# A change to a kernel

A Trainium2 kernel in raw Bass. Each change is traced through the code before it is run; then its result is given, and at the end why.

## The inputs

From the reference program:

~~~python
kernel_name = 'mk_seq_preln_d1_jaxref_r4_1837bf'
_drawn_inputs = setup_inputs
def setup_inputs(seed: int=0):
    np.random.seed(seed)
    _w = jnp.asarray
    def _L0_attn_setup():
        import jax, jax.numpy as jnp
        import numpy as np
        MAX_WAVELENGTH = 10000.0
        NEG_INF = -1000000000.0
        def apply_rope(x):
            S, D = (x.shape[1], x.shape[-1])
            inv_freq = 1.0 / MAX_WAVELENGTH ** (jnp.arange(0, D, 2, dtype=jnp.float32) / D)
            t = jnp.arange(S, dtype=jnp.float32)[:, None] * inv_freq[None, :]
            emb = jnp.concatenate([t, t], axis=-1)
            cos = jnp.cos(emb)[None, :, None, :].astype(x.dtype)
            sin = jnp.sin(emb)[None, :, None, :].astype(x.dtype)
            x1, x2 = jnp.split(x, 2, axis=-1)
            rotated = jnp.concatenate([-x2, x1], axis=-1)
            return x * cos + rotated * sin
        key = jax.random.key(seed)
        k1, k2, k3 = jax.random.split(key, 3)
        B, S, dim = (2, 512, 256)
        x = jax.random.normal(k1, (B, S, dim), dtype=jnp.float32)
        w_qkv = jax.random.normal(k2, (dim, 3 * dim), dtype=jnp.float32) * dim ** (-0.5)
        w_proj = jax.random.normal(k3, (dim, dim), dtype=jnp.float32) * dim ** (-0.5)
        b_proj = jnp.zeros((dim,), dtype=jnp.float32)
        return {'x': x, 'w_qkv': w_qkv, 'w_proj': w_proj, 'b_proj': b_proj}
    _L0_attn_in = _L0_attn_setup()
    def _L0_ffn_setup():
        import jax, jax.numpy as jnp
        import numpy as np
        INPUT_SIZE = 256
        OUTPUT_SIZE = 256
        key = jax.random.key(seed)
        kx, kt, kp, ktn, kpn = jax.random.split(key, 5)
        x = jax.random.normal(kx, (8, 512, INPUT_SIZE), dtype=jnp.float32)
        theta = jax.random.normal(kt, (INPUT_SIZE, OUTPUT_SIZE), dtype=jnp.float32) * 0.02
        phi = jax.random.normal(kp, (INPUT_SIZE, OUTPUT_SIZE), dtype=jnp.float32) * 0.02
        theta_noise = jax.random.normal(ktn, (INPUT_SIZE, OUTPUT_SIZE), dtype=jnp.float32) * 0.01
        phi_noise = jax.random.normal(kpn, (INPUT_SIZE, OUTPUT_SIZE), dtype=jnp.float32) * 0.01
        return {'x': x, 'theta': theta, 'phi': phi, 'theta_noise': theta_noise, 'phi_noise': phi_noise}
    _L0_ffn_in = _L0_ffn_setup()
    _d = {'L0_attn_x': _L0_attn_in['x'], 'L0_attn_w_qkv': _L0_attn_in['w_qkv'], 'L0_attn_w_proj': _L0_attn_in['w_proj'], 'L0_attn_b_proj': _L0_attn_in['b_proj'], 'L0_ffn_theta': _L0_ffn_in['theta'], 'L0_ffn_phi': _L0_ffn_in['phi'], 'L0_ffn_theta_noise': _L0_ffn_in['theta_noise'], 'L0_ffn_phi_noise': _L0_ffn_in['phi_noise']}
    _x0 = _d['L0_attn_x']
    _d['L0_attn_x'] = jax.random.normal(jax.random.fold_in(jax.random.key(seed), 1), (4, 2048, 256), dtype=_x0.dtype)
    del _x0
    return _d
def setup_inputs(seed=0):
    import zlib
    import numpy as np
    out = dict(_drawn_inputs(seed))
    spreads = {'L0_attn_b_proj': (0.0, 0.1)}
    factors = {'L0_ffn_theta': 8.0, 'L0_ffn_theta_noise': 8.0}
    for name, (base, spread) in spreads.items():
        noise = np.random.default_rng([zlib.crc32(name.encode()), seed]).standard_normal(out[name].shape)
        drawn = base * np.exp(spread * noise) if base else spread * noise
        out[name] = jnp.asarray(drawn.astype(out[name].dtype))
    for name, factor in factors.items():
        out[name] = (out[name] * factor).astype(out[name].dtype)
    return out
~~~

## The kernel

This version passes the check below. Parts that the changes do not touch are left out, as marked.

~~~python
from contextlib import ExitStack
import numpy as np
import concourse.bass as bass
from concourse import mybir
from concourse.alu_op_type import AluOpType as ALU
ACT = mybir.ActivationFunctionType
AX = mybir.AxisListType
F32 = mybir.dt.float32
BF16 = mybir.dt.bfloat16
P = 128
BATCH, SEQ, DIM, HEADS = 4, 2048, 256, 16
HD = DIM // HEADS
HG = 4
GROUPS = HEADS // HG
UNITS = BATCH * GROUPS
PAIRS = UNITS // 2
KT = DIM // P
SPAN = 512
SPANS = SEQ // SPAN
SUB = SPAN // P
TILES = SEQ // P
BLOCKS = BATCH * SPANS
VW = 32
VC = HD + 1
EPS = 1e-5
NEG = -1e30
Q_PARTS = (0, 0, 0, 1, 1, 2)
K_PARTS = (0, 1, 2, 0, 1, 0)
SLOTS = len(Q_PARTS)
SPLIT_ROWS = SLOTS * HD
MAX_PARTS = 3
ROWS = SPLIT_ROWS + MAX_PARTS
STEPS = [(t, j) for t in range(SPANS) for j in range(SUB * (t + 1))]
NSTEP = len(STEPS)
RING = 3
PROBS = 4
VALUES = 2
ROPE_OPS = 7
SPLIT_OPS = 5
STAT_OPS = 9
ROOT_OPS = 5
ANGLE_OPS = 10
LOADS = 2 * SLOTS * 16
def first_column(s):
    t, j = STEPS[s]
    return max(0, P * (j - SUB * t))
def width(s):
    return SPAN - first_column(s)
WORK = [sum(width(i) for i in range(s)) for s in range(NSTEP + 1)]
SPAN_AT = [WORK[STEPS.index((t, 0))] / WORK[NSTEP] for t in range(SPANS)]
def together(j):
    return max(1, SUB // (j + 1)) if j < 2 else 1
def maxima(t):
    out = []
    for j in range(SUB):
        for h in range(HG):
            out += [(SUB * t + j, h, 1, c) for c in range(t)]
            if h % together(j) == together(j) - 1:
                out.append((SUB * t + j, h + 1 - together(j), together(j), t))
    return out
def max_width(tile, c):
    return SPAN if c < tile // SUB else P * (tile % SUB + 1)
MAX_LEAD = 0.56
QK_LEAD = 0.5
X_LEAD = 0.1
V_LEAD = 0.5
SLACK = 0.2
PATIENCE = 0.1
TRIG_AT = 2.0
COARSE = ("max", "turn", "scores")
TURN_COST = 0.1
MAX_FIRST = 0.0
HOLD = 1.0
MAX_SLACK = 0.1
def finish_set(n):
    return n % 2 if n >= BLOCKS - SPANS else 0
def same_set(n):
    before = [m for m in range(n) if finish_set(m) == finish_set(n)]
    return len(before), before[-1] if before else None
def plan():
    jobs, banked = {}, {}
    def job(name, engine, took, at, after=(), lag=None):
        lag = {"PE": 0.2, "ACT": 0.13, "DVE": 0.14, "POOL": 0.17}[engine] if lag is None else lag
        jobs[name] = (engine, took, at, [a for a in after if a in jobs], lag)
    def with_bank(name, last, engine, took, at, after=()):
        banked[name] = ("out", last)
        job(("out", last), engine, took, at, [last, *after])
    order_max = before_max = before_qk = before_score = before_values = None
    def begun(at):
        u = int(at // 1)
        return ("scores", u, max(s for s in range(NSTEP) if WORK[s] <= (at - u) * WORK[NSTEP]), 0)
# ... lines 92 to 108 left out
    for at, kind, u, c in sorted(todo):
        if kind == "x":
            n = u
            unit = GROUPS * (n // SPANS)
            job(("xload", n), "SP", 0.1, at, [("xt", n - 2, 1)], 4.2)
            job(("stats", n), "DVE", 2.1, at, [("xload", n), ("apply", n - 2), begun(at - SLACK)])
            job(("dev", n), "POOL", 2.0, at, [("stats", n), ("apply", n - 1)])
            job(("apply", n), "DVE", 1.4, at, [("dev", n)])
# ... lines 117 to 119 left out
        elif kind == "qk":
# ... lines 121 to 124 left out
                job(("qk", u, c, k), "PE", 0.86, at - HOLD * k, [("out", ("xt", n, k)), before_qk, ("rope", *ago, 1), begun(at - SLACK)])
                before_qk = ("qk", u, c, k)
            with_bank(("qk", u, c, 0), ("qk", u, c, 1), "ACT", 0.5, at, [("rope", *ago, 1)])
            job(("rot", u, c), "SP", 0.3, at, [("out", ("qk", u, c, 1)), ("rope", *ago, 1)], 2.4)
            last = ((i - 1) // SPANS, (i - 1) % SPANS)
            for n in range(ROPE_OPS):
                after = [("out", ("qk", u, c, 1)), ("rope", u, c, n - 1), ("rope", *last, ROPE_OPS - 1)]
# ... lines 132 to 134 left out
                    job(("rope", u, c, n), "DVE", 0.68, at, after)
                else:
                    job(("rope", u, c, n), "POOL", 0.7 if n in (3, 5) else 1.28, at, after)
            job(("keep", u, c), "SP", 0.1, at, [("rope", u, c, ROPE_OPS - 1), ("fetch", *ago)], 2.4)
            job(("fetch", u, c), "SP", 1.0, at, [("keep", u, c), ("scores", u - 2, NSTEP - 1, 1)], 4.0)
        elif kind == "v":
            n = SPANS * (u // 2) + c
            for j in range(SUB):
                job(("v", u, c, j), "PE", 0.43, at - HOLD * (j > 0), [("out", ("xt", n, 1)), ("v", u, c, j - 1), begun(at - SLACK)])
            with_bank(("v", u, c, 0), ("v", u, c, SUB - 1), "ACT", 0.5, at)
        elif kind == "max":
# ... lines 146 to 152 left out
                with_bank(name, name, "DVE", 0.07 + wide / 970, at + step * done / total)
                before_max, done = name, done + wide
            job(("rowmax", u, c), "DVE", 0.25, at, [("out", before_max)])
            job(("split", u, c), "POOL", 1.3, at - 0.2, [("rowmax", u, c)])
            job(("turn", u, c), "PE", 0.1, at - 0.2, [("split", u, c)])
            with_bank(("turn", u, c), ("turn", u, c), "DVE", 0.2, at)
            job(("rows", u, c), "SP", 0.3, at, [("out", ("turn", u, c))], 2.4)
        elif kind == "trig":
            job(("trig",), "SP", 0.6, at, [begun(at - SLACK)], 5.0)
            for n in range(ANGLE_OPS):
                job(("angle", n), "DVE", 1.3, at, [("trig",), ("angle", n - 1)])
            for k in range(KT):
                job(("sin", k), "ACT", 2.0, at, [("angle", ANGLE_OPS - 1), ("sin", k - 1)])
        elif kind == "finish":
            n = u
            unit, t = GROUPS * (n // SPANS) + GROUPS - 1, n % SPANS
            prev = same_set(n)[1]
            free = [("qk", UNITS - 1, SPANS - 1, KT - 1), ("v", PAIRS - 1, SPANS - 1, SUB - 1)] if finish_set(n) else []
            job(("den", n), "SP", 0.1, at, [("store", unit, t), ("keepinv", prev), ("den", n - 1), begun(at - SLACK)], 2.2)
            job(("heads", n), "SP", 0.2, at, [("store", unit, t), ("wave", prev, SUB - 1), ("sin", KT - 1), ("heads", n - 1), *free], 2.5)
            job(("x3", n), "SP", 0.1, at, [("final", prev), ("x3", n - 1), begun(at - SLACK), *free], 4.2)
            job(("bias", n), "POOL", 1.3, at, [("x3", n), ("bias", n - 1)])
            job(("invert", n), "DVE", 0.5, at, [("den", n), ("invert", n - 1)])
            job(("keepinv", n), "SP", 0.1, at, [("invert", n), ("keepinv", n - 1)], 2.2)
            job(("inverse", n), "SP", 0.2, at, [("keepinv", n), ("add", prev), ("inverse", n - 1), *free], 2.5)
            job(("scale", n), "DVE", 1.25, at, [("heads", n), ("inverse", n), ("scale", n - 1)])
            for a in range(2):
                job(("proj", n, a), "PE", 8 * 4 * DIM / 2 / 2400, at + 0.1, [("scale", n), ("proj", n, a - 1), ("proj", n - 1, 1)])
# ... lines 181 to 192 left out
                    job(("power", n, j // 2), "POOL", 1.35, at + 0.2 + 0.05 * j, [("out", ("wave", n, j)), ("power", n - 1, 1)])
            job(("modulus", n), "ACT", 3.5, at + 0.4, [("power", n, 1), ("modulus", n - 1)])
            job(("add", n), "POOL", 2.5, at + 0.4, [("modulus", n), ("add", n - 1)])
            job(("final", n), "SP", 0.1, at + 0.4, [("add", n), ("final", n - 1)], 3.0)
        else:
            t = c
            for j in range(SUB * (t + 1)):
# ... lines 200 to 217 left out
                         ("out", ("v", u // 2, t, SUB - 1))])
                    before_values = ("values", u, first)
            job(("lift", u, t), "ACT", 0.6, at - 0.1, [before_values])
            job(("store", u, t), "SP", 0.1, at, [("lift", u, t)], 2.4)
    left = {name: len(j[3]) for name, j in jobs.items()}
    follow, ready_at = {}, {}
    for name, j in jobs.items():
# ... lines 225 to 228 left out
    free = dict.fromkeys(engines, 0.0)
    out = {e: [] for e in engines}
    ends, line = {}, {"ACT": [], "DVE": []}
    held, bank, prior = [None] * RING, {}, {}
    exact = None
    for name, n in left.items():
        if n == 0:
            ready_at[name] = 0.0
            ready[jobs[name][0]].append(name)
    def choice(e):
        found = []
        for name in ready[e]:
            at = ready_at[name]
            if name in banked:
                if all(o and o not in ends for o in held):
                    continue
                at = max(at, min(ends.get(o, 0.0) for o in held if not o or o in ends))
            if name[0] == "out" and line[e][0] != name:
                continue
            change = e == "PE" and exact == (name[0] in COARSE)
            found.append((max(at, free[e]) + TURN_COST * change, jobs[name][2], name))
        if not found:
            return None
        soon = min(found)[0] + PATIENCE
        return min((f for f in found if f[0] <= soon), key=lambda f: f[1])
    while any(ready.values()):
        start, _, name, e = min((*c, e) for e in engines if (c := choice(e)))
        _, took, _, _, lag = jobs[name]
        if e == "PE":
            exact = name[0] not in COARSE
        ready[e].remove(name)
        out[e].append(name)
        free[e] = start + took
# ... lines 262 to 277 left out
ORDER, BANK, PRIOR, READER, ENDS = plan()
NUMBER = {}
for _e in ("ACT", "DVE"):
    NUMBER |= {item: n for n, item in enumerate(name for name in ORDER["PE"] if READER.get(name) == _e)}
def layer_kernel(nc, x, w_qk, w_v, w_proj, b_proj, theta, phi, theta_noise, phi_noise, cosines, sines,
# ... lines 283 to 288 left out
    with ExitStack() as ctx:
        def sb(name, shape, dt=F32):
            return ctx.enter_context(nc.sbuf_tensor(name, shape, dt))
        def sem(name):
            return ctx.enter_context(nc.semaphore(name))
        banks = ctx.enter_context(nc.psum_tensor("banks", [P, 8, 512], F32))
# ... lines 295 to 298 left out
        stack_q = [sb(f"stack_q{n}", [P, SPANS, HG, SPAN], BF16) for n in range(2)]
        stack_k = [sb(f"stack_k{n}", [P, SPANS, HG, SPAN], BF16) for n in range(2)]
        v_one = [sb(f"v_one{n}", [P, TILES, 2 * HG, VC]) for n in range(2)]
        probs = sb("probs", [P, PROBS, HG, SPAN])
        wqk = sb("wqk", [P, GROUPS, KT, P])
# ... lines 304 to 306 left out
        rot = sb("rot", [P, 2, SPAN])
# ... lines 308 to 327 left out
        cos_t = sb("cos_t", [P, SEQ])
        sin_t = sb("sin_t", [P, SEQ])
        wave = sb("wave", [P, KT, 2 * DIM])
# ... lines 331 to 350 left out
        scores_pair = [banks[:, 0:2, :], banks[:, 2:4, :]]
        ring = psum[4:4 + RING]
        out_bank = psum[7]
        s_wqk = sem("query_key_weights_loaded")
        s_wv = sem("value_weights_loaded")
        s_tables = sem("rotation_tables_loaded")
        s_corner = sem("diagonal_mask_loaded")
        s_ones = sem("ones_loaded")
        s_trig_in = sem("trig_loaded")
# ... lines 360 to 386 left out
        s_fetch = [sem(f"slots_loaded{n}") for n in range(2)]
# ... lines 388 to 398 left out
        s_emptied = {"ACT": sem("bank_emptied_by_scalar"), "DVE": sem("bank_emptied_by_vector")}
        def filled(engine, item):
            engine.wait_ge(s_filled[READER[item]], NUMBER[item] + 1)
        def emptied(engine, item):
            engine.wait_ge(s_emptied[READER[item]], NUMBER[item] + 1)
        def rope(engine, ops, u, c, n):
            i = SPANS * u + c
            span = slice(c * SPAN, (c + 1) * SPAN)
            if ROPE_OPS * i + n:
                engine.wait_ge(s_rope, ROPE_OPS * i + n)
            if n == 0:
                emptied(engine, ("qk", u, c, 1))
                if i == 0:
                    engine.wait_ge(s_tables, 32)
                ins = ops.tensor_tensor(turned[:, :], raw[:, i % 2, :], cos_t[:, span], ALU.mult)
            elif n == 1:
                engine.wait_ge(s_rot[i % 2], 64 * (i // 2 + 1))
                ins = ops.tensor_tensor(crossed[:, :], rot[:, i % 2, :], sin_t[:, span], ALU.mult)
            elif n == 2:
                ins = ops.tensor_tensor(turned[:, :], turned[:, :], crossed[:, :], ALU.add)
            elif n == 3:
                if i >= 2:
                    engine.wait_ge(s_keep[i % 2], 16 * (i // 2))
                ins = ops.tensor_copy(parts[:, i % 2, 0, :], turned[:, :])
            elif n == 4:
# ... lines 424 to 429 left out
        with nc.Block() as block:
            @block.sync
            def _(sp):
                def load_block(n):
                    if n >= 2:
                        filled(sp, ("xt", n - 2, KT - 1))
                    sp.dma_start(xin[:, n % 2, :, :], x_v[n]).then_inc(s_xin[n % 2], 16)
                def swap_halves(u, c):
                    i = SPANS * u + c
                    emptied(sp, ("qk", u, c, 1))
                    if i >= 2:
                        sp.wait_ge(s_rope, ROPE_OPS * (i - 2) + 2)
                    for at in range(0, P, P // 2):
                        for own, other in ((at, at + 32), (at + 32, at)):
                            sp.dma_start(rot[own:own + 32, i % 2, :], raw[other:other + 32, i % 2, :]).then_inc(s_rot[i % 2], 16)
                def keep_parts(u, c):
                    i = SPANS * u + c
                    sp.wait_ge(s_rope, ROPE_OPS * (i + 1))
                    if i >= 2:
                        sp.wait_ge(s_fetch[i % 2], LOADS * (i // 2))
                    sp.dma_start(split[i % 2].rearrange("m r n -> r m n"), parts[:, i % 2, :, :]).then_inc(s_keep[i % 2], 16)
                def fetch_slots(u, c):
                    i = SPANS * u + c
                    sp.wait_ge(s_keep[i % 2], 16 * (i // 2 + 1))
                    if u >= 2:
                        sp.wait_ge(s_scores, 2 * NSTEP * (u - 1))
                    for side, (tile, which) in enumerate(((stack_q, Q_PARTS), (stack_k, K_PARTS))):
                        for slot, part in enumerate(which):
                            rows = split[i % 2, part, side * P // 2:(side + 1) * P // 2, :]
                            sp.dma_start(tile[u % 2][slot * HD:(slot + 1) * HD, c, :, :],
                                         rows.rearrange("(d h) n -> d h n", h=HG)).then_inc(s_fetch[i % 2], 16)
                def lay_rows(u, t):
                    i = SPANS * u + t
                    emptied(sp, ("turn", u, t))
                    if u >= 2:
                        sp.wait_ge(s_scores, 2 * NSTEP * (u - 1))
                    count = HG * SUB
                    for m in range(MAX_PARTS):
                        to = stack_q[u % 2][SPLIT_ROWS + m:SPLIT_ROWS + m + 1, t, :, :]
                        sp.dma_start(to.rearrange("m h (j n) -> m (h j) n", j=SUB),
                                     max_t[m * count:(m + 1) * count, i % 2, :]).then_inc(s_rows[i % 2], 16)
                def store_sums(u, t):
                    i = SPANS * u + t
                    sp.wait_ge(s_lift, i + 1)
                    sp.dma_start(sums_v[(u // GROUPS) * SPANS + t, u % GROUPS, :, :], o_raw[:, i % 2, :]).then_inc(s_ostore[i % 2], 16)
                def load_late():
                    for src, dst, half in ((theta, trig_a, 0), (phi, trig_a, 1), (theta_noise, trig_b, 0), (phi_noise, trig_b, 1)):
                        view = dst.rearrange("p (k s n) -> p k s n", k=KT, s=2)[:, :, half, :]
                        sp.dma_start(view, src.rearrange("(k p) n -> p k n", p=P)).then_inc(s_trig_in, 16)
                    sp.dma_start(wproj[:, :, :], w_proj.rearrange("(k p) n -> p k n", p=P)).then_inc(s_late, 16)
                    sp.dma_start(bias[:, :], b_proj.rearrange("(a n) -> a n", a=1).to_broadcast([P, DIM])).then_inc(s_late, 16)
                def sums_stored(n):
                    i = SPANS * (GROUPS * (n // SPANS) + GROUPS - 1) + n % SPANS
                    sp.wait_ge(s_ostore[i % 2], 16 * (i // 2 + 1))
                def take_late(n):
                    if finish_set(n):
                        filled(sp, ("qk", UNITS - 1, SPANS - 1, KT - 1))
                        filled(sp, ("v", PAIRS - 1, SPANS - 1, SUB - 1))
                def load_denominators(n):
                    f, (count, prev) = finish_set(n), same_set(n)
                    sums_stored(n)
                    if count:
                        sp.wait_ge(s_keepinv[f], 16 * count)
                    rows = sums_by_head[n, :, HD, :].rearrange("r (a s) -> r a s", a=P // HEADS)
                    sp.dma_start(denominators[:, f, :], rows).then_inc(s_den[f], 16)
                def keep_inverses(n):
                    f = finish_set(n)
                    sp.wait_ge(s_inverted, n + 1)
                    sp.dma_start(inverse_v[n].rearrange("r (a s) -> r a s", a=P // HEADS), denominators[:, f, :]).then_inc(s_keepinv[f], 16)
                def load_heads(n):
                    f, (count, prev) = finish_set(n), same_set(n)
                    sums_stored(n)
                    if n == 0:
                        sp.wait_ge(s_sin, KT)
                    if prev is not None:
                        filled(sp, ("wave", prev, SUB - 1))
                    take_late(n)
                    for k in range(KT):
                        heads = slice(k * HEADS // KT, (k + 1) * HEADS // KT)
                        sp.dma_start(heads_t[f][:, k, :], sums_by_head[n, heads, 0:HD, :]).then_inc(s_heads[f], 16)
                def load_inverses(n):
                    f, (count, prev) = finish_set(n), same_set(n)
                    sp.wait_ge(s_keepinv[f], 16 * (count + 1))
                    if n == 0:
                        sp.wait_ge(s_sin, KT)
                    if prev is not None:
                        sp.wait_ge(s_add, prev + 1)
                    take_late(n)
                    for k in range(KT):
                        heads = slice(k * HEADS // KT, (k + 1) * HEADS // KT)
                        rows = inverse_v[n, heads, :].unsqueeze(1).to_broadcast([HEADS // KT, HD, SPAN])
                        sp.dma_start(inverse3[f][:, k, :], rows).then_inc(s_invload[f], 16)
                def load_block3(n):
                    f, (count, prev) = finish_set(n), same_set(n)
                    if count:
                        sp.wait_ge(s_out[f], 16 * count)
                    take_late(n)
                    sp.dma_start(mid[f][:, :, :], x_v[n]).then_inc(s_x3[f], 16)
                def store_block(n):
                    f = finish_set(n)
                    sp.wait_ge(s_add, n + 1)
                    sp.dma_start(out_v[n], mid[f][:, :, :]).then_inc(s_out[f], 16)
                load_block(0)
                sp.dma_start(ident[:, :], identity).then_inc(s_ident, 16)
                sp.dma_start(wqk[:, :, :, :], w_qk.rearrange("g p k n -> p g k n")).then_inc(s_wqk, 16)
                load_block(1)
                sp.dma_start(wv[:, :, :], w_v.rearrange("(k p) n -> p k n", p=P)).then_inc(s_wv, 16)
                for name in ORDER["SP"]:
                    kind = name[0]
                    if kind == "xload" and name[1] >= 2:
                        load_block(name[1])
# ... lines 541 to 567 left out
            def _(pe):
                def bank_of(item):
                    if PRIOR[item] is not None:
                        emptied(pe, PRIOR[item])
                    return ring[BANK[item]]
                def turn_block(n, k):
                    pe.wait_ge(s_xn, n + 1)
                    bank = bank_of(("xt", n, k))
                    for j in range(SUB):
                        mm = nc.tensor.transpose(bank[:, j * P:(j + 1) * P], xin[:, n % 2, j, k * P:(k + 1) * P], ident[:, :])
                    mm.then_inc(s_filled["ACT"], 1)
                def turn_block3(n, k):
                    pe.wait_ge(s_xn3, n + 1)
                    bank = bank_of(("xt3", n, k))
                    for j in range(SUB):
                        mm = nc.tensor.transpose(bank[:, j * P:(j + 1) * P], normed3[finish_set(n)][:, j, k * P:(k + 1) * P], ident[:, :])
                    mm.then_inc(s_filled["ACT"], 1)
                def project_out(n, a):
                    pe.wait_ge(s_scaled, n + 1)
                    if n == 0:
                        pe.wait_ge(s_late, 32)
                    bank = bank_of(("proj", n, a))
                    for j in range(2):
                        at = (2 * a + j) * P
                        for k in range(KT):
                            mm = nc.tensor.matmul(bank[:, j * DIM:(j + 1) * DIM], heads_t[finish_set(n)][:, k, at:at + P], wproj[:, k, :],
                                                  start=(k == 0), stop=(k == KT - 1))
                    mm.then_inc(s_filled["DVE"], 1)
                def waves(n, j):
                    emptied(pe, ("xt3", n, KT - 1))
                    if n == 0:
                        pe.wait_ge(s_sin, KT)
                    bank = bank_of(("wave", n, j))
                    for k in range(KT):
                        mm = nc.tensor.matmul(bank, turned3[finish_set(n)][:, k, j * P:(j + 1) * P], wave[:, k, :], start=(k == 0), stop=(k == KT - 1))
                    mm.then_inc(s_filled["ACT"], 1)
                def project(u, c, k):
                    item = ("qk", u, c, 1)
                    n = SPANS * (u // GROUPS) + c
                    emptied(pe, ("xt", n, k))
                    if k == 0:
                        bank_of(item)
                    mm = nc.tensor.matmul(ring[BANK[item]], wqk[:, u % GROUPS, k, :], x_t[:, k, c * SPAN:(c + 1) * SPAN],
                                          start=(k == 0), stop=(k == KT - 1), skip_group_check=True)
                    if k == KT - 1:
                        mm.then_inc(s_filled["ACT"], 1)
                def project_values(q, c, j):
# ... lines 615 to 617 left out
                        emptied(pe, ("xt", n, 0))
                        emptied(pe, ("xt", n, 1))
                        bank_of(item)
                    at = c * SPAN + j * P
                    for k in range(KT):
                        mm = nc.tensor.matmul(ring[BANK[item]][:, j * P:(j + 1) * P], x_t[:, k, at:at + P],
                                              wv[:, k, (q % 2) * P:(q % 2 + 1) * P], start=(k == 0), stop=(k == KT - 1))
                    if j == SUB - 1:
                        mm.then_inc(s_filled["ACT"], 1)
                def maximum_scores(u, tile, h, count, c):
                    t, j = tile // SUB, tile % SUB
                    i = SPANS * u + t
                    if j == 0 and c == 0 and (h == 0 or t == 0):
                        pe.wait_ge(s_fetch[i % 2], LOADS * (i // 2 + 1))
                    bank = bank_of(("max", u, tile, h, count, c))
                    wide = max_width(tile, c)
# ... lines 634 to 640 left out
                def turn_maximum(u, t):
                    i = SPANS * u + t
                    pe.wait_ge(s_split, SPLIT_OPS * (i + 1))
                    bank = bank_of(("turn", u, t)).bitcast(BF16)
                    nc.tensor.transpose(bank[0:MAX_PARTS * HG * SUB, 0:P], max_parts[:, i % 2, :, :].rearrange("p m r -> p (m r)"),
                                        ident_bf[:, :]).then_inc(s_filled["DVE"], 1)
                def scores(u, s, pair):
                    t, j = STEPS[s]
                    g = NSTEP * u + s
                    w0 = first_column(s)
                    if j == 0 and pair == 0:
                        i = SPANS * u + t
                        pe.wait_ge(s_rows[i % 2], 16 * MAX_PARTS * (i // 2 + 1))
                    if g > 0:
                        pe.wait_ge(s_exp, 2 * (g - 1) + pair + 1)
                    for h in (2 * pair, 2 * pair + 1):
                        mm = nc.tensor.matmul(scores_bank[h][:, w0:SPAN], stack_k[u % 2][0:ROWS, j // SUB, h, (j % SUB) * P:(j % SUB + 1) * P],
                                              stack_q[u % 2][0:ROWS, t, h, w0:SPAN], start=True, stop=True)
                    mm.then_inc(s_scores, 1)
                def values(u, s):
                    t, j = STEPS[s]
                    g = NSTEP * u + s
                    w0 = first_column(s)
                    pe.wait_ge(s_exp, 2 * g + 2)
                    if j >= SUB * t:
                        pe.wait_ge(s_masked, (SUB * SPANS) * u + j + 1)
                    if j == 0:
                        if SPANS * u + t:
                            pe.wait_ge(s_lift, SPANS * u + t)
                        emptied(pe, ("v", u // 2, t, SUB - 1))
                    for h in range(HG):
                        mm = nc.tensor.matmul(out_bank[VW * h:VW * h + VC, w0:SPAN], v_one[u // 2 % 2][:, j, HG * (u % 2) + h, :],
                                              probs[:, g % PROBS, h, w0:SPAN], start=(j == 0), stop=(j == SUB * (t + 1) - 1))
                    mm.then_inc(s_av, 1)
                pe.wait_ge(s_ident, 16)
                pe.wait_ge(s_pool_setup, 5)
                pe.wait_ge(s_clear, 1)
                pe.wait_ge(s_wqk, 16)
                pe.wait_ge(s_wv, 16)
                pe.wait_ge(s_ones, 32)
                for name in ORDER["PE"]:
                    kind = name[0]
                    if kind == "xt":
# ... lines 684 to 704 left out
            def _(act):
# ... lines 706 to 732 left out
                def exps(g, pair):
                    s = g % NSTEP
                    w0 = first_column(s)
                    act.wait_ge(s_scores, 2 * g + pair + 1)
                    if g >= PROBS and pair == 0:
                        act.wait_ge(s_av, g - PROBS + 1)
                    nc.scalar.activation(probs[:, g % PROBS, 2 * pair:2 * pair + 2, w0:SPAN], scores_pair[pair][:, :, w0:SPAN],
                                         ACT.Exp).then_inc(s_exp, 1)
                def lift(u, t):
                    i = SPANS * u + t
                    act.wait_ge(s_av, NSTEP * u + STEPS.index((t, SUB * (t + 1) - 1)) + 1)
                    if i >= 2:
                        act.wait_ge(s_ostore[i % 2], 16 * (i // 2))
                    nc.scalar.activation(o_raw[:, i % 2, :], out_bank, ACT.Copy).then_inc(s_lift, 1)
                def modulus(n):
                    act.wait_ge(s_power, 2 * n + 2)
                    nc.scalar.activation(power[finish_set(n)], power[finish_set(n)], ACT.Sqrt).then_inc(s_modulus, 1)
                def table(k):
                    act.wait_ge(s_angle, ANGLE_OPS)
                    nc.scalar.activation(wave[:, k, :], trig_a.rearrange("p (k n) -> p k n", k=KT)[:, k, :], ACT.Sin).then_inc(s_sin, 1)
                act.dma_start(corner_t, corner).then_inc(s_corner, 16)
                act.dma_start(cos_t[:, :], cosines).then_inc(s_tables, 16)
                act.dma_start(sin_t[:, :], sines).then_inc(s_tables, 16)
                for n in range(2):
                    act.dma_start(stack_k[n][SPLIT_ROWS:ROWS, :, :, :].rearrange("m c h n -> m (c h n)").bitcast(F32), ones).then_inc(s_ones, 16)
                for name in ORDER["ACT"]:
                    if name[0] == "out":
# ... lines 760 to 783 left out
                def normalise(n):
                    half = n % 2
                    dve.wait_ge(s_root, ROOT_OPS * (n + 1))
                    for j in range(SUB):
                        ins = nc.vector.tensor_scalar(xin[:, half, j, :], xin[:, half, j, :], mv[:, half, j, 0:1], rstd[:, j:j + 1],
                                                      ALU.subtract, ALU.mult)
                    ins.then_inc(s_xn, 1)
                def block_stats3(n):
                    base = STAT_OPS * n
                    emptied(dve, ("proj", n, 1))
                    if n:
                        dve.wait_ge(s_xn3, n)
                    for j in range(SUB):
                        nc.vector.bn_stats(stats3[:, j, :], mid[finish_set(n)][:, j, :]).then_inc(s_stat3, 1)
                    dve.wait_ge(s_stat3, base + 4)
                    for j in range(SUB):
                        nc.vector.bn_aggr(mv3[:, j, :], stats3[:, j, :]).then_inc(s_stat3, 1)
                    dve.wait_ge(s_stat3, base + 8)
                    nc.vector.tensor_scalar(variance3[:, :], mv3[:, :, 1], EPS, None, ALU.add).then_inc(s_stat3, 1)
                def normalise3(n):
                    dve.wait_ge(s_root3, ROOT_OPS * (n + 1))
                    for j in range(SUB):
                        ins = nc.vector.tensor_scalar(normed3[finish_set(n)][:, j, :], mid[finish_set(n)][:, j, :], mv3[:, j, 0:1], rstd3[:, j:j + 1],
                                                      ALU.subtract, ALU.mult)
                    ins.then_inc(s_xn3, 1)
                def invert(n):
                    f = finish_set(n)
                    dve.wait_ge(s_den[f], 16 * (same_set(n)[0] + 1))
                    nc.vector.reciprocal(denominators[:, f, :], denominators[:, f, :]).then_inc(s_inverted, 1)
                def scale_heads(n):
                    f, (count, prev) = finish_set(n), same_set(n)
                    dve.wait_ge(s_heads[f], 16 * KT * (count + 1))
                    dve.wait_ge(s_invload[f], 16 * KT * (count + 1))
                    nc.vector.tensor_tensor(heads_t[f][:, :, :], heads_t[f][:, :, :], inverse3[f][:, :, :], ALU.mult).then_inc(s_scaled, 1)
# ... lines 818 to 825 left out
                        nc.vector.tensor_copy(max_t[:, i % 2, :], bank.bitcast(BF16)[0:MAX_PARTS * HG * SUB, 0:P]).then_inc(s_emptied["DVE"], 1)
# ... lines 827 to 831 left out
                        nc.vector.tensor_tensor(rows, bank.rearrange("p (j d) -> p j d", j=2), rows, ALU.add).then_inc(s_emptied["DVE"], 1)
# ... lines 833 to 841 left out
                def row_maximum(u, t):
                    i = SPANS * u + t
                    emptied(dve, ("max", u, SUB * t + SUB - 1, HG - 1, 1, t))
                    if i >= 2:
                        dve.wait_ge(s_split, SPLIT_OPS * (i - 2) + 1)
                    by_head = row_max[:, i % 2, :].rearrange("p (h j) -> p j h", h=HG)
                    nc.vector.tensor_reduce(by_head, chunk_max[:, i % 2, :, :, 0:t + 1], AX.X, ALU.max).then_inc(s_rowmax, 1)
# ... lines 849 to 905 left out
                def inverse_deviation(base, chain, var, guess, correction, result):
                    nc.gpsimd.tensor_tensor(guess[:, :], var, power_t[:, :], ALU.pow).then_inc(chain, 1)
                    pool.wait_ge(chain, base + 1)
                    nc.gpsimd.tensor_tensor(correction[:, :], guess[:, :], guess[:, :], ALU.mult).then_inc(chain, 1)
                    pool.wait_ge(chain, base + 2)
                    nc.gpsimd.tensor_tensor(correction[:, :], correction[:, :], var, ALU.mult).then_inc(chain, 1)
                    pool.wait_ge(chain, base + 3)
                    nc.gpsimd.tensor_scalar(correction[:, :], correction[:, :], -0.5, 1.5, ALU.mult, ALU.add).then_inc(chain, 1)
                    pool.wait_ge(chain, base + 4)
                    nc.gpsimd.tensor_tensor(result[:, :], guess[:, :], correction[:, :], ALU.mult).then_inc(chain, 1)
                def deviation(n):
                    if n == 0:
                        pool.wait_ge(s_pool_setup, 5)
                    else:
                        pool.wait_ge(s_xn, n)
                    pool.wait_ge(s_stat, STAT_OPS * (n + 1))
                    inverse_deviation(ROOT_OPS * n, s_root, variance[:, n % 2, :], guess, correction, rstd)
                def deviation3(n):
                    if n:
                        pool.wait_ge(s_xn3, n)
                    pool.wait_ge(s_stat3, STAT_OPS * (n + 1))
                    inverse_deviation(ROOT_OPS * n, s_root3, variance3[:, :], guess3, correction3, rstd3)
                def add_bias(n):
                    if n == 0:
                        pool.wait_ge(s_late, 32)
                    f = finish_set(n)
                    pool.wait_ge(s_x3[f], 16 * (same_set(n)[0] + 1))
                    nc.gpsimd.tensor_tensor(mid[f][:, :, :], mid[f][:, :, :], bias[:, :].unsqueeze(1).to_broadcast([P, SUB, DIM]),
                                            ALU.add).then_inc(s_bias, 1)
                def sum_squares(n, a):
                    emptied(pool, ("wave", n, 2 * a + 1))
                    f = finish_set(n)
                    nc.gpsimd.tensor_tensor(power[f][:, 2 * a:2 * a + 2, :], squares[f][:, :, 0:DIM], squares[f][:, :, DIM:2 * DIM],
                                            ALU.add).then_inc(s_power, 1)
                def add_modulus(n):
                    pool.wait_ge(s_modulus, n + 1)
                    f = finish_set(n)
                    nc.gpsimd.tensor_tensor(mid[f][:, :, :], mid[f][:, :, :], power[f], ALU.add).then_inc(s_add, 1)
# ... lines 944 to 958 left out
                def mask(u, s):
                    g = NSTEP * u + s
                    w0 = first_column(s)
                    pool.wait_ge(s_exp, 2 * g + 2)
                    square = probs[:, g % PROBS, :, w0:w0 + P]
                    nc.gpsimd.affine_select(out=square, in_=square, compare_op=ALU.is_ge, fill=0.0, base=0,
                                            pattern=[[0, HG], [1, P]], channel_multiplier=-1).then_inc(s_masked, 1)
# ... lines 966 to 989 left out
def tables():
    inv = (np.float32(1.0) / np.float32(10000.0) ** (np.arange(0, HD, 2, dtype=np.float32) / np.float32(HD))).astype(np.float32)
    angle = np.arange(SEQ, dtype=np.float32)[:, None] * inv[None, :]
    cos, sin = np.cos(angle).astype(np.float32), np.sin(angle).astype(np.float32)
    cos, sin = np.concatenate([cos, cos], 1), np.concatenate([-sin, sin], 1)
    scale = np.array([HD ** -0.5, 1.0], np.float32)
    def lay(t):
        t = t.T[None, :, None, :] * scale[:, None, None, None]
        return np.ascontiguousarray(np.broadcast_to(t, (2, HD, HG, SEQ)).reshape(P, SEQ).astype(np.float32))
    corner = np.where(np.arange(P)[None, :] > np.arange(P)[:, None], np.float32(NEG), np.float32(0))
    one = np.full((MAX_PARTS, SPANS * HG * SPAN // 2), 0x3F803F80, np.uint32).view(np.float32)
    return lay(cos), lay(sin), np.eye(P, dtype=np.float32), corner, one
def kernel(L0_attn_x, L0_attn_w_qkv, L0_attn_w_proj, L0_attn_b_proj, L0_ffn_theta, L0_ffn_phi,
# ... lines 1003 to 1005 left out
    cosines, sines, eye, corner, one = tables()
    w = np.asarray(L0_attn_w_qkv)
    w_qk = w[:, :2 * DIM].reshape(KT, P, 2, GROUPS, HG, HD).transpose(3, 1, 0, 2, 5, 4).reshape(GROUPS, P, KT, P)
# ... lines 1009 to 1015 left out
    args = [nc.dram_tensor(name, a.shape, F32, kind="ExternalInput").ap() for name, a in arrays.items()]
    split = nc.dram_tensor("split", [2, 3, P, SPAN], BF16, kind="Internal").ap()
    sums = nc.dram_tensor("sums", [BLOCKS * HEADS * VW, SPAN], F32, kind="Internal").ap()
    inverses = nc.dram_tensor("inverses", [BLOCKS * HEADS, SPAN], F32, kind="Internal").ap()
    out = nc.dram_tensor("out", [BATCH, SEQ, DIM], F32, kind="ExternalOutput").ap()
# ... lines 1021 to 1023 left out
~~~

## The check

Each version is built for the chip and then run in the instruction-level simulator with its race detector on. The run must end, and the outputs must be finite and agree with the reference within bounds. A version can fail by a data race, a semaphore race, a deadlock, NaN or inf, wrong values, a read of memory that it has not written, or a refusal by the build. The simulator fills memory that was never written with NaN and refuses most reads of bytes that still belong to an earlier tile. The race detector takes semaphore waits and drains, with what follows from them, as order. Queue order serves between TensorE's matmuls and transposes, except in the row-tile case below; on another engine it does not order a compute instruction's write after an earlier compute instruction's read, whatever the distance. It also counts as data races, when nothing orders them, two engines on one PSUM bank and 32-partition quadrant, reads included; two matmuls from different row tiles of one tiling mode into one bank and quadrant; and two Pool instructions in which different Q7 cores both read or both write the same 16 partitions, the cores being counted from each operand's start partition. A wait on an engine's compute instruction covers its earlier compute instructions. Most reads of SBUF or PSUM bytes last written under another tensor's name are refused, padding included.

## Change 1, to the kernel above

~~~diff
--- before.py
+++ after.py
@@ -26,6 +26,7 @@
 NEG = -1e30
 Q_PARTS = (0, 0, 0, 1, 1, 2)
 K_PARTS = (0, 1, 2, 0, 1, 0)
+SLOT_RUNS = ((0, 0, 0, 3, True), (0, 3, 1, 2, True), (0, 5, 2, 1, True), (1, 0, 0, 3, False), (1, 3, 0, 2, False), (1, 5, 0, 1, True))
 SLOTS = len(Q_PARTS)
 SPLIT_ROWS = SLOTS * HD
 MAX_PARTS = 3
@@ -34,13 +35,13 @@
 NSTEP = len(STEPS)
 RING = 3
 PROBS = 4
-VALUES = 2
+VALUES = 1
 ROPE_OPS = 7
 SPLIT_OPS = 5
 STAT_OPS = 9
 ROOT_OPS = 5
 ANGLE_OPS = 10
-LOADS = 2 * SLOTS * 16
+LOADS = len(SLOT_RUNS) * 16
 def first_column(s):
     t, j = STEPS[s]
     return max(0, P * (j - SUB * t))
@@ -64,13 +65,16 @@
 QK_LEAD = 0.5
 X_LEAD = 0.1
 V_LEAD = 0.5
-SLACK = 0.2
+SLACK = 0.4
 PATIENCE = 0.1
 TRIG_AT = 2.0
 COARSE = ("max", "turn", "scores")
 TURN_COST = 0.1
 MAX_FIRST = 0.0
 HOLD = 1.0
+STICK = 0.05
+RUN = 4.0
+TURN_LAG = 1.0
 MAX_SLACK = 0.1
 def finish_set(n):
     return n % 2 if n >= BLOCKS - SPANS else 0
@@ -110,7 +114,7 @@
         if kind == "x":
             n = u
             unit = GROUPS * (n // SPANS)
-            job(("xload", n), "SP", 0.1, at, [("xt", n - 2, 1)], 4.2)
+            job(("xload", n), "SP", 0.45, at, [("xt", n - 2, 1)], (4.8, 8.0)[n] if n < 2 else 4.2)
             job(("stats", n), "DVE", 2.1, at, [("xload", n), ("apply", n - 2), begun(at - SLACK)])
             job(("dev", n), "POOL", 2.0, at, [("stats", n), ("apply", n - 1)])
             job(("apply", n), "DVE", 1.4, at, [("dev", n)])
@@ -125,7 +129,7 @@
                 job(("qk", u, c, k), "PE", 0.86, at - HOLD * k, [("out", ("xt", n, k)), before_qk, ("rope", *ago, 1), begun(at - SLACK)])
                 before_qk = ("qk", u, c, k)
             with_bank(("qk", u, c, 0), ("qk", u, c, 1), "ACT", 0.5, at, [("rope", *ago, 1)])
-            job(("rot", u, c), "SP", 0.3, at, [("out", ("qk", u, c, 1)), ("rope", *ago, 1)], 2.4)
+            job(("rot", u, c), "SP", 2.4, at, [("out", ("qk", u, c, 1)), ("rope", *ago, 1)], 1.8)
             last = ((i - 1) // SPANS, (i - 1) % SPANS)
             for n in range(ROPE_OPS):
                 after = [("out", ("qk", u, c, 1)), ("rope", u, c, n - 1), ("rope", *last, ROPE_OPS - 1)]
@@ -135,8 +139,8 @@
                     job(("rope", u, c, n), "DVE", 0.68, at, after)
                 else:
                     job(("rope", u, c, n), "POOL", 0.7 if n in (3, 5) else 1.28, at, after)
-            job(("keep", u, c), "SP", 0.1, at, [("rope", u, c, ROPE_OPS - 1), ("fetch", *ago)], 2.4)
-            job(("fetch", u, c), "SP", 1.0, at, [("keep", u, c), ("scores", u - 2, NSTEP - 1, 1)], 4.0)
+            job(("keep", u, c), "SP", 0.45, at, [("rope", u, c, ROPE_OPS - 1), ("fetch", *ago)], 2.4)
+            job(("fetch", u, c), "SP", 2.7, at, [("keep", u, c), ("scores", u - 2, NSTEP - 1, 1)], 2.2)
         elif kind == "v":
             n = SPANS * (u // 2) + c
             for j in range(SUB):
@@ -153,12 +157,12 @@
                 with_bank(name, name, "DVE", 0.07 + wide / 970, at + step * done / total)
                 before_max, done = name, done + wide
             job(("rowmax", u, c), "DVE", 0.25, at, [("out", before_max)])
-            job(("split", u, c), "POOL", 1.3, at - 0.2, [("rowmax", u, c)])
+            job(("split", u, c), "POOL", 1.3, at - 0.2, [("rowmax", u, c)], TURN_LAG)
             job(("turn", u, c), "PE", 0.1, at - 0.2, [("split", u, c)])
             with_bank(("turn", u, c), ("turn", u, c), "DVE", 0.2, at)
-            job(("rows", u, c), "SP", 0.3, at, [("out", ("turn", u, c))], 2.4)
+            job(("rows", u, c), "SP", 1.7, at, [("out", ("turn", u, c))], 1.8)
         elif kind == "trig":
-            job(("trig",), "SP", 0.6, at, [begun(at - SLACK)], 5.0)
+            job(("trig",), "SP", 2.6, at, [begun(at - SLACK)], 5.0)
             for n in range(ANGLE_OPS):
                 job(("angle", n), "DVE", 1.3, at, [("trig",), ("angle", n - 1)])
             for k in range(KT):
@@ -168,13 +172,13 @@
             unit, t = GROUPS * (n // SPANS) + GROUPS - 1, n % SPANS
             prev = same_set(n)[1]
             free = [("qk", UNITS - 1, SPANS - 1, KT - 1), ("v", PAIRS - 1, SPANS - 1, SUB - 1)] if finish_set(n) else []
-            job(("den", n), "SP", 0.1, at, [("store", unit, t), ("keepinv", prev), ("den", n - 1), begun(at - SLACK)], 2.2)
-            job(("heads", n), "SP", 0.2, at, [("store", unit, t), ("wave", prev, SUB - 1), ("sin", KT - 1), ("heads", n - 1), *free], 2.5)
-            job(("x3", n), "SP", 0.1, at, [("final", prev), ("x3", n - 1), begun(at - SLACK), *free], 4.2)
+            job(("den", n), "SP", 0.5, at, [("store", unit, t), ("keepinv", prev), ("den", n - 1), begun(at - SLACK)], 2.2)
+            job(("heads", n), "SP", 1.1, at, [("store", unit, t), ("wave", prev, SUB - 1), ("sin", KT - 1), ("heads", n - 1), *free], 2.5)
+            job(("x3", n), "SP", 0.45, at, [("final", prev), ("x3", n - 1), begun(at - SLACK), *free], 4.2)
             job(("bias", n), "POOL", 1.3, at, [("x3", n), ("bias", n - 1)])
             job(("invert", n), "DVE", 0.5, at, [("den", n), ("invert", n - 1)])
-            job(("keepinv", n), "SP", 0.1, at, [("invert", n), ("keepinv", n - 1)], 2.2)
-            job(("inverse", n), "SP", 0.2, at, [("keepinv", n), ("add", prev), ("inverse", n - 1), *free], 2.5)
+            job(("keepinv", n), "SP", 0.35, at, [("invert", n), ("keepinv", n - 1)], 2.2)
+            job(("inverse", n), "SP", 1.1, at, [("keepinv", n), ("add", prev), ("inverse", n - 1), *free], 4.5)
             job(("scale", n), "DVE", 1.25, at, [("heads", n), ("inverse", n), ("scale", n - 1)])
             for a in range(2):
                 job(("proj", n, a), "PE", 8 * 4 * DIM / 2 / 2400, at + 0.1, [("scale", n), ("proj", n, a - 1), ("proj", n - 1, 1)])
@@ -193,7 +197,7 @@
                     job(("power", n, j // 2), "POOL", 1.35, at + 0.2 + 0.05 * j, [("out", ("wave", n, j)), ("power", n - 1, 1)])
             job(("modulus", n), "ACT", 3.5, at + 0.4, [("power", n, 1), ("modulus", n - 1)])
             job(("add", n), "POOL", 2.5, at + 0.4, [("modulus", n), ("add", n - 1)])
-            job(("final", n), "SP", 0.1, at + 0.4, [("add", n), ("final", n - 1)], 3.0)
+            job(("final", n), "SP", 0.4, at + 0.4, [("add", n), ("final", n - 1)], 3.0)
         else:
             t = c
             for j in range(SUB * (t + 1)):
@@ -218,7 +222,7 @@
                          ("out", ("v", u // 2, t, SUB - 1))])
                     before_values = ("values", u, first)
             job(("lift", u, t), "ACT", 0.6, at - 0.1, [before_values])
-            job(("store", u, t), "SP", 0.1, at, [("lift", u, t)], 2.4)
+            job(("store", u, t), "SP", 0.35, at, [("lift", u, t)], 2.4)
     left = {name: len(j[3]) for name, j in jobs.items()}
     follow, ready_at = {}, {}
     for name, j in jobs.items():
@@ -230,7 +234,7 @@
     out = {e: [] for e in engines}
     ends, line = {}, {"ACT": [], "DVE": []}
     held, bank, prior = [None] * RING, {}, {}
-    exact = None
+    exact, since = None, 0.0
     for name, n in left.items():
         if n == 0:
             ready_at[name] = 0.0
@@ -246,7 +250,8 @@
             if name[0] == "out" and line[e][0] != name:
                 continue
             change = e == "PE" and exact == (name[0] in COARSE)
-            found.append((max(at, free[e]) + TURN_COST * change, jobs[name][2], name))
+            stick = STICK * change if free[e] - since < RUN else 0.0
+            found.append((max(at, free[e]) + TURN_COST * change, jobs[name][2] + stick, name))
         if not found:
             return None
         soon = min(found)[0] + PATIENCE
@@ -255,6 +260,8 @@
         start, _, name, e = min((*c, e) for e in engines if (c := choice(e)))
         _, took, _, _, lag = jobs[name]
         if e == "PE":
+            if exact != (name[0] not in COARSE):
+                since = start
             exact = name[0] not in COARSE
         ready[e].remove(name)
         out[e].append(name)
@@ -351,9 +358,9 @@
         scores_pair = [banks[:, 0:2, :], banks[:, 2:4, :]]
         ring = psum[4:4 + RING]
         out_bank = psum[7]
-        s_wqk = sem("query_key_weights_loaded")
+        s_wqk = [sem(f"query_key_weights_loaded{n}") for n in range(2)]
         s_wv = sem("value_weights_loaded")
-        s_tables = sem("rotation_tables_loaded")
+        s_tables = [sem(f"rotation_tables_loaded{n}") for n in range(2)]
         s_corner = sem("diagonal_mask_loaded")
         s_ones = sem("ones_loaded")
         s_trig_in = sem("trig_loaded")
@@ -408,8 +415,8 @@
                 engine.wait_ge(s_rope, ROPE_OPS * i + n)
             if n == 0:
                 emptied(engine, ("qk", u, c, 1))
-                if i == 0:
-                    engine.wait_ge(s_tables, 32)
+                if i < 2:
+                    engine.wait_ge(s_tables[i], 32)
                 ins = ops.tensor_tensor(turned[:, :], raw[:, i % 2, :], cos_t[:, span], ALU.mult)
             elif n == 1:
                 engine.wait_ge(s_rot[i % 2], 64 * (i // 2 + 1))
@@ -453,11 +460,12 @@
                     sp.wait_ge(s_keep[i % 2], 16 * (i // 2 + 1))
                     if u >= 2:
                         sp.wait_ge(s_scores, 2 * NSTEP * (u - 1))
-                    for side, (tile, which) in enumerate(((stack_q, Q_PARTS), (stack_k, K_PARTS))):
-                        for slot, part in enumerate(which):
-                            rows = split[i % 2, part, side * P // 2:(side + 1) * P // 2, :]
-                            sp.dma_start(tile[u % 2][slot * HD:(slot + 1) * HD, c, :, :],
-                                         rows.rearrange("(d h) n -> d h n", h=HG)).then_inc(s_fetch[i % 2], 16)
+                    for side, slot, part, count, same in SLOT_RUNS:
+                        rows = split[i % 2, part:part + (1 if same else count), side * P // 2:(side + 1) * P // 2, :]
+                        if same:
+                            rows = rows.to_broadcast([count, P // 2, SPAN])
+                        tile = (stack_q, stack_k)[side][u % 2][slot * HD:(slot + count) * HD, c, :, :]
+                        sp.dma_start(tile.rearrange("p h n -> p (h n)"), rows.rearrange("m (d h) n -> m d (h n)", h=HG)).then_inc(s_fetch[i % 2], 16)
                 def lay_rows(u, t):
                     i = SPANS * u + t
                     emptied(sp, ("turn", u, t))
@@ -531,9 +539,10 @@
                     sp.dma_start(out_v[n], mid[f][:, :, :]).then_inc(s_out[f], 16)
                 load_block(0)
                 sp.dma_start(ident[:, :], identity).then_inc(s_ident, 16)
-                sp.dma_start(wqk[:, :, :, :], w_qk.rearrange("g p k n -> p g k n")).then_inc(s_wqk, 16)
+                sp.dma_start(wqk[:, 0, :, :], w_qk[0]).then_inc(s_wqk[0], 16)
                 load_block(1)
                 sp.dma_start(wv[:, :, :], w_v.rearrange("(k p) n -> p k n", p=P)).then_inc(s_wv, 16)
+                sp.dma_start(wqk[:, 1:GROUPS, :, :], w_qk[1:GROUPS].rearrange("g p k n -> p g k n")).then_inc(s_wqk[1], 16)
                 for name in ORDER["SP"]:
                     kind = name[0]
                     if kind == "xload" and name[1] >= 2:
@@ -607,6 +616,8 @@
                     emptied(pe, ("xt", n, k))
                     if k == 0:
                         bank_of(item)
+                        if u < 2 and c == 0:
+                            pe.wait_ge(s_wqk[u], 16)
                     mm = nc.tensor.matmul(ring[BANK[item]], wqk[:, u % GROUPS, k, :], x_t[:, k, c * SPAN:(c + 1) * SPAN],
                                           start=(k == 0), stop=(k == KT - 1), skip_group_check=True)
                     if k == KT - 1:
@@ -618,6 +629,8 @@
                         emptied(pe, ("xt", n, 0))
                         emptied(pe, ("xt", n, 1))
                         bank_of(item)
+                        if q == 0 and c == 0:
+                            pe.wait_ge(s_wv, 16)
                     at = c * SPAN + j * P
                     for k in range(KT):
                         mm = nc.tensor.matmul(ring[BANK[item]][:, j * P:(j + 1) * P], x_t[:, k, at:at + P],
@@ -650,6 +663,8 @@
                     w0 = first_column(s)
                     if j == 0 and pair == 0:
                         i = SPANS * u + t
+                        if i == 0:
+                            pe.wait_ge(s_ones, 32)
                         pe.wait_ge(s_rows[i % 2], 16 * MAX_PARTS * (i // 2 + 1))
                     if g > 0:
                         pe.wait_ge(s_exp, 2 * (g - 1) + pair + 1)
@@ -675,9 +690,6 @@
                 pe.wait_ge(s_ident, 16)
                 pe.wait_ge(s_pool_setup, 5)
                 pe.wait_ge(s_clear, 1)
-                pe.wait_ge(s_wqk, 16)
-                pe.wait_ge(s_wv, 16)
-                pe.wait_ge(s_ones, 32)
                 for name in ORDER["PE"]:
                     kind = name[0]
                     if kind == "xt":
@@ -751,8 +763,9 @@
                     act.wait_ge(s_angle, ANGLE_OPS)
                     nc.scalar.activation(wave[:, k, :], trig_a.rearrange("p (k n) -> p k n", k=KT)[:, k, :], ACT.Sin).then_inc(s_sin, 1)
                 act.dma_start(corner_t, corner).then_inc(s_corner, 16)
-                act.dma_start(cos_t[:, :], cosines).then_inc(s_tables, 16)
-                act.dma_start(sin_t[:, :], sines).then_inc(s_tables, 16)
+                for n, columns in enumerate((slice(0, SPAN), slice(SPAN, SEQ))):
+                    act.dma_start(cos_t[:, columns], cosines[:, columns]).then_inc(s_tables[n], 16)
+                    act.dma_start(sin_t[:, columns], sines[:, columns]).then_inc(s_tables[n], 16)
                 for n in range(2):
                     act.dma_start(stack_k[n][SPLIT_ROWS:ROWS, :, :, :].rearrange("m c h n -> m (c h n)").bitcast(F32), ones).then_inc(s_ones, 16)
                 for name in ORDER["ACT"]:
~~~

### Trace

1. The hunks, in order.
- SLOT_RUNS is added; VALUES goes from 2 to 1; LOADS from 2*6*16 = 192 to 6*16 = 96.
- SLACK, STICK, RUN, TURN_LAG, SP job times and lags, and the PE choice rule in `plan()` alter the orders in ORDER.
- `s_wqk` and `s_tables` become pairs of semaphores.
- `rope` waits on `s_tables[i]` for i < 2.
- `fetch_slots` issues 6 DMAs in place of 12, into `stack_q`/`stack_k`.
- `wqk` is loaded in two DMAs (group 0, groups 1 to 3).
- The PE waits on wqk, wv and ones move from the head of the queue to `project`, `project_values` and `scores`.
- `cos_t`/`sin_t` are loaded in columns 0:512 and 512:2048.

2. Does SLOT_RUNS reproduce Q_PARTS and K_PARTS? The q side has slots 0-2 with part 0 repeated, 3-4 with part 1 repeated, and 5 with part 2, which is (0,0,0,1,1,2). The k side has slots 0-2 from parts 0:3, 3-4 from parts 0:2, and 5 from part 0, which is (0,1,2,0,1,0). Every slot is written exactly once, so partitions 0:96 of each stack are covered. The map is the old one.

3. Do the elements land in place? For (0,0,0,3,True), `split[i % 2, 0:1, 0:64, :]` is [1,64,512], broadcast to [3,64,512], then "m (d h) n -> m d (h n)" gives [3,16,2048]. Row d*4+h has stride 512, so (h n) is one run of 2048. The destination `tile[0:48, c, :, :]` viewed as "p (h n)" is [48,2048], with p = 16m+d. This equals the old per-slot [16,4,512] copy. For (1,3,0,2,False) the source is [2,16,2048] and the destination partitions are 48:80, side 1 taking split rows 64:128.

4. Are those operands legal? The SBUF side walks partitions in dim 0 only, and the later dim stays within c's 2048 elements; the Trainium skill's DMA page requires just this and lets a source repeat. The ranks differ, [3,16,2048] against [48,2048]. `load_denominators` already pairs [16,8,64] with [128,64], and `load_inverses` pairs a zero-step [8,16,512] with [128,512], so the builder takes both forms. A leading broadcast appears in the `b_proj` load. A small outermost dim costs engines, not correctness. This closes.

5. Does the count agree? Six DMAs of 16 give 96 per i on `s_fetch[i % 2]`. `maximum_scores` waits for 96 at i = 0, 96 at i = 1, 192 at i = 2, and 96*16... at the last i = 63, LOADS*32 = 3072 after 32 rounds. `keep_parts(2)` waits for 96 before rewriting `split[0]`, and fetch(2) waits for `s_keep[0]` ≥ 32, which follows. So round 2's increments cannot fill round 0's wait, and the DRAM reads precede the overwrite. Partial sums are never awaited on printed lines.

6. Can rope read an unloaded table column? i = 0 reads 0:512 after `s_tables[0]` ≥ 32, both cos and sin of piece 0. i = 1 reads 512:1024 after `s_tables[1]` ≥ 32, which covers through 2048. i = 2 and 3 add no wait, but each rope op waits for `s_rope` ≥ 7i+n; at i = 2 that is 14, after the i = 1 op that waited. Op n = 1, which reads `sin_t`, waits for the n = 0 op likewise, even on the other engine. i = 4 rereads columns 0:512. Each semaphore gets exactly 2*16. This closes through the `s_rope` chain.

7. Can `project` read unloaded weights? u = 0 uses group 0 and waits at c = 0, k = 0 on `s_wqk[0]`. u = 1 waits on `s_wqk[1]`, which covers groups 1 to 3. u = 2 relies on PE having passed that wait; `before_qk` chains every qk job, and rope itself needs i in order, so qk(1,0,0) precedes u = 2. k = 1 follows k = 0 in the chain. `w_qk[0]` is [P,KT,P], matching `wqk[:, 0, :, :]`. Both DMAs are issued by SP before ORDER with no wait in front except none for blocks 0 and 1, so there is no cycle.

8. Is `s_wv` waited before every v matmul? The wait stands in the j == 0 branch for q = 0, c = 0 (the condition's line is left out, but `bank_of(item)` shares it). v(0,1,*) is not chained to v(0,0,*) in the plan, so could it be placed first? v(0,1) needs `xt` of block 1. `dev` 1 comes after `apply` 0 and takes 2.0, then `apply` 1 takes 1.4, and xload 1's lag is 8.0 against 4.8. v(0,0) is ready microseconds earlier and carries the lower `at`, with max work not yet ready before rope and fetch. It goes first; ORDER is fixed at build time, so run-time speed cannot reverse it.

9. Is the ones row safe? `ones` goes to partitions 96:99 of both `stack_k`. `scores` reads 0:ROWS = 0:99, and the first one, i = 0, j = 0, pair 0, waits for 32, covering both stacks. Later scores sit behind it in PE order. The rows read by `maximum_scores` are left out; rows 96:99 of `stack_q` are filled by `lay_rows` from those same maxima, so a maximum that read them would precede its own input. Fetch writes 0:96, disjoint from ones.

10. Could the new order deadlock? Each engine's list comes from one simulated schedule, so it is acyclic for the dependencies it holds. SP waits compared with jobs: load_block with xt n-2; swap with out qk and rope of ago; keep with fetch of ago; fetch with keep and scores u-2; rows with turn, which lies behind fetch u; den, heads, x3, keepinv and final match. `load_inverses(0)` also waits on `s_sin`, absent from its job. Trig is aimed at 2.0, while finish 0 needs store of unit 3, over a unit later, so SP has issued trig already. The new PE waits depend only on preamble DMAs.

11. Does the plan code itself run? `since` is rebound in `plan`, and `choice` reads it by closure; `exact` None gives `change` False; for other engines `change` is False, so stick is 0. The (4.8, 8.0)[n] index is guarded by n < 2. VALUES = 1 divides every span's step count; the lines using it in `plan` and `values` dispatch are left out, but `values(u, s)` guards itself with `s_exp` 2g+2, `s_masked` and `s_lift`, while `exps` waits for `s_av` ≥ g-3. Ring banks still go through PRIOR and `emptied`.

12. Weighing: no fault was met. The riskiest new access is wqk group 2 at u = 2 without its own wait, closed by `if u < 2 and c == 0` with the `before_qk` chain; next is v's `s_wv` wait, closed by the plan's order. What remains is the unseen plan lines under a new order. The forecast is that the version passes.

Verdict before the run: it passes the check (chance of passing: 84 in 100).

### Result

The version passed the check.

## Why change 1 passed

A near version failed with a semaphore race:

~~~text
SemaphoreRace: DVE (I-21011) waits for semaphore $102 rotation_tables_loaded >= 32, which can be met by Activation (I-16972) (incremented it to 16), Activation (I-16973) (incremented it to 32) and also by Activation (I-16974) (incremented it to 48), Activation (I-16975) (incremented it to 64): on hardware the wait may pass after either.
~~~

From that version to this one:

~~~diff
--- before.py
+++ after.py
@@ -359,7 +359,7 @@
         ring = psum[4:4 + RING]
         out_bank = psum[7]
-        s_wqk = sem("query_key_weights_loaded")
+        s_wqk = [sem(f"query_key_weights_loaded{n}") for n in range(2)]
         s_wv = sem("value_weights_loaded")
-        s_tables = sem("rotation_tables_loaded")
+        s_tables = [sem(f"rotation_tables_loaded{n}") for n in range(2)]
         s_corner = sem("diagonal_mask_loaded")
         s_ones = sem("ones_loaded")
@@ -417,5 +417,5 @@
                 emptied(engine, ("qk", u, c, 1))
                 if i < 2:
-                    engine.wait_ge(s_tables, 32 * (i + 1))
+                    engine.wait_ge(s_tables[i], 32)
                 ins = ops.tensor_tensor(turned[:, :], raw[:, i % 2, :], cos_t[:, span], ALU.mult)
             elif n == 1:
@@ -540,8 +540,8 @@
                 load_block(0)
                 sp.dma_start(ident[:, :], identity).then_inc(s_ident, 16)
-                sp.dma_start(wqk[:, 0, :, :], w_qk[0]).then_inc(s_wqk, 16)
+                sp.dma_start(wqk[:, 0, :, :], w_qk[0]).then_inc(s_wqk[0], 16)
                 load_block(1)
                 sp.dma_start(wv[:, :, :], w_v.rearrange("(k p) n -> p k n", p=P)).then_inc(s_wv, 16)
-                sp.dma_start(wqk[:, 1:GROUPS, :, :], w_qk[1:GROUPS].rearrange("g p k n -> p g k n")).then_inc(s_wqk, 16)
+                sp.dma_start(wqk[:, 1:GROUPS, :, :], w_qk[1:GROUPS].rearrange("g p k n -> p g k n")).then_inc(s_wqk[1], 16)
                 for name in ORDER["SP"]:
                     kind = name[0]
@@ -618,5 +618,5 @@
                         bank_of(item)
                         if u < 2 and c == 0:
-                            pe.wait_ge(s_wqk, 16 * (u + 1))
+                            pe.wait_ge(s_wqk[u], 16)
                     mm = nc.tensor.matmul(ring[BANK[item]], wqk[:, u % GROUPS, k, :], x_t[:, k, c * SPAN:(c + 1) * SPAN],
                                           start=(k == 0), stop=(k == KT - 1), skip_group_check=True)
@@ -764,7 +764,7 @@
                     nc.scalar.activation(wave[:, k, :], trig_a.rearrange("p (k n) -> p k n", k=KT)[:, k, :], ACT.Sin).then_inc(s_sin, 1)
                 act.dma_start(corner_t, corner).then_inc(s_corner, 16)
-                for columns in (slice(0, SPAN), slice(SPAN, SEQ)):
-                    act.dma_start(cos_t[:, columns], cosines[:, columns]).then_inc(s_tables, 16)
-                    act.dma_start(sin_t[:, columns], sines[:, columns]).then_inc(s_tables, 16)
+                for n, columns in enumerate((slice(0, SPAN), slice(SPAN, SEQ))):
+                    act.dma_start(cos_t[:, columns], cosines[:, columns]).then_inc(s_tables[n], 16)
+                    act.dma_start(sin_t[:, columns], sines[:, columns]).then_inc(s_tables[n], 16)
                 for n in range(2):
                     act.dma_start(stack_k[n][SPLIT_ROWS:ROWS, :, :, :].rearrange("m c h n -> m (c h n)").bitcast(F32), ones).then_inc(s_ones, 16)
~~~

The easiest place to break is the split of one table load into two pieces that are awaited separately. Four DMAs now fill `cos_t` and `sin_t`, and the first rope (i = 0) must wait for columns 0:512 only. The line that keeps it right is `s_tables = [sem(f"rotation_tables_loaded{n}") for n in range(2)]`, with `engine.wait_ge(s_tables[i], 32)`: each semaphore gets exactly two increments of 16, so 32 can only mean both DMAs of that piece.

The near version put all four on one semaphore and waited for `32 * (i + 1)`. At i = 0 that is 32 out of a total of 64. The message names DVE waiting for `rotation_tables_loaded >= 32`, which increments of I-16972 and I-16973 can meet, and also those of I-16974 and I-16975. The DMA page of the Trainium skill gives the rule: DMAs in flight together finish on engines independently, so a shared count can pass before the earlier one has landed.

`s_wqk` had the same shape in the near version: a wait for 16 out of 32, with two DMAs in flight. It is likely a second race, but the message does not name it. In the passing version `s_wqk[u]` has one DMA each. Before the change, each semaphore was awaited only at its full total, 32 and 16.

On a chip. No chip run of this version is shown, and a pass in the simulator leaves that open.

The trace in hindsight. The forecast was right. Steps 6 and 7 decided it: "Each semaphore gets exactly 2*16" and one DMA per `s_wqk`, though the trace did not say that a shared semaphore would race. Step 5 is false in "`maximum_scores` waits for 96 at i = 0, 96 at i = 1, 192 at i = 2, and 96*16... at the last i = 63": the last wait is 96 * 32 = 3072, as its own next words give. Step 7's "with no wait in front except none for blocks 0 and 1" is garbled but true: there is no wait. Step 8 rested on a guess at the built order and on the left-out condition in `project_values`; step 9 partly on left-out lines of `maximum_scores`; step 11 on left-out plan lines. The pass settles these for the simulator only.

When one load is split into several DMAs so that a consumer can start after the first piece, give each separately awaited piece its own semaphore, and check that every wait asks for the full total of the DMAs that can be in flight on it, unless the uncounted ones are issued only after a wait for the counted ones, as `keep_parts` does for `s_fetch`.
